# A change to a kernel

A Trainium2 kernel in Tile for eight cores. Each change is traced through the code before it is run; then its result is given, and at the end why.

## The inputs

From the reference program:

~~~python
kernel_name = 'mk_sandwich_d1_jaxref_r8_ecb6a4'
~~~

The reference program's inputs, by name, type and shape, before any split over the cores:

~~~text
L0_attn_x: bfloat16 [16, 256, 256]
L0_attn_in_proj_w: bfloat16 [1288, 256]
L0_attn_conv_w: bfloat16 [768, 4]
L0_attn_conv_b: bfloat16 [768]
L0_attn_dt_bias: bfloat16 [8]
L0_attn_A_log: bfloat16 [8]
L0_attn_D: bfloat16 [8]
L0_attn_norm_w: bfloat16 [512]
L0_attn_out_proj_w: bfloat16 [256, 512]
L0_ffn_gate_w: bfloat16 [64, 256]
L0_ffn_w_gate: bfloat16 [64, 176, 256]
L0_ffn_w_up: bfloat16 [64, 176, 256]
L0_ffn_w_down: bfloat16 [64, 256, 176]
L0_ffn_sh_gate: bfloat16 [352, 256]
L0_ffn_sh_up: bfloat16 [352, 256]
L0_ffn_sh_down: bfloat16 [256, 352]
~~~

## The kernel

This version passes the check below.

~~~python
from contextlib import ExitStack
import concourse.bass as bass
from concourse import mybir
from concourse.kernels.custom_comms import mesh
BF = mybir.dt.bfloat16
F32 = mybir.dt.float32
FP16 = mybir.dt.float16
I16 = mybir.dt.int16
I32 = mybir.dt.int32
U32 = mybir.dt.uint32
AF = mybir.ActivationFunctionType
OP = mybir.AluOpType
AX = mybir.AxisListType
ALLC = ("core_a", "core_b", "hbm")
G8 = [list(range(8))]
EPS = 1e-5
NE = 8
KT = 6
KS = 3
NOV = NE * (KT - KS)
NOV0 = 6
NH = 4
def input_shard_spec():
    return {
        "L0_attn_x": (ALLC, None, None),
        "L0_ffn_w_gate": (ALLC, None, None),
        "L0_ffn_w_up": (ALLC, None, None),
        "L0_ffn_w_down": (ALLC, None, None),
    }
def kernel(tc, ins, outs):
    nc = tc.nc
    V, S, T, P, Y_ = nc.vector, nc.scalar, nc.tensor, nc.gpsimd, nc.sync
    Xd = nc.dram_tensor("Xd", (4096, 256), BF)
    Yd = nc.dram_tensor("Yd", (4096 + 384, 256), BF)
    with tc.sbuf_pool(name="cst", bufs=1) as cst, \
         tc.sbuf_pool(name="wk", bufs=2) as wk, \
         ExitStack() as es_:
        ps_cm = tc.psum_pool(name="ps", bufs=1)
        ps = ps_cm.__enter__()
        at_cm = tc.sbuf_pool(name="at", bufs=1)
        at = at_cm.__enter__()
        nmm = 4
        def pt(shape, dt, tag, bufs):
            return ps.tile(shape, dt, name=tag, tag=tag, bufs=bufs)
        def tp(shape, dt=BF):
            return pt(shape, dt, "tp", 2)
        def mm(shape):
            return pt(shape, F32, "mm", nmm)
        def wtp(shape, dt=BF):
            return pt(shape, dt, "wt", 2)
        x_bf = cst.tile([128, 4, 256], BF, name="x_bf")
        Y_.dma_start(out=x_bf[:], in_=ins["L0_attn_x"][:, :, :].flatten_outer_dims().rearrange("(j p) d -> p j d", p=128))
        win = at.tile([128, 10, 256], BF, name="win")
        wi = ins["L0_attn_in_proj_w"]
        wind = at.tile([8, 256], BF, name="wind")
        cw_b = at.tile([128, 6, 4], BF, name="cw_b")
        cb_b = at.tile([128, 6], BF, name="cb_b")
        nw_b = at.tile([128, 4], BF, name="nw_b")
        hv_b = at.tile([128, 3, 8], BF, name="hv_b")
        with nc.allow_non_contiguous_dma(reason="small vectors"):
            S.dma_start(out=wind[:], in_=wi[1280:1288, :])
            S.dma_start(out=win[:, 8:10, :], in_=wi[1024:1280, :].rearrange("(j p) d -> p j d", p=128))
            for i, nm in enumerate(["L0_attn_dt_bias", "L0_attn_A_log", "L0_attn_D"]):
                Y_.dma_start(out=hv_b[:, i, :], in_=ins[nm][:].partition_broadcast(128))
            S.dma_start(out=win[:, 4:8, :], in_=wi[512:1024, :].rearrange("(j p) d -> p j d", p=128))
            S.dma_start(out=cw_b[:], in_=ins["L0_attn_conv_w"][:, :].rearrange("(j p) k -> p j k", p=128))
            Y_.dma_start(out=cb_b[:], in_=ins["L0_attn_conv_b"][:].rearrange("(j p) -> p j", p=128))
            S.dma_start(out=win[:, 0:4, :], in_=wi[0:512, :].rearrange("(j p) d -> p j d", p=128))
            Y_.dma_start(out=nw_b[:], in_=ins["L0_attn_norm_w"][:].rearrange("(j p) -> p j", p=128))
        nhalf = cst.tile([128, 8], F32, name="nhalf")
        V.memset(nhalf[:], -0.5)
        S.preload_act_table_set("natural_log_exp_and_others")
        def iota(dst, pattern, base=0, cm=0):
            P.iota(dst, pattern=pattern, base=base, channel_multiplier=cm, allow_small_or_imprecise_dtypes=True)
        cmp_ = cst.tile([128, 128], FP16, name="cmp_")
        iota(cmp_[:], [[1, 128]], 0, -1)
        ident_t = cst.tile([128, 128], BF, name="ident_t")
        P.tensor_scalar(ident_t[:], cmp_[:], 0.0, None, op0=OP.is_equal)
        ident = ident_t[:]
        uext_t = cst.tile([128, 256], BF, name="uext_t")
        P.tensor_scalar(uext_t[:, 0:128], cmp_[:], 0.0, None, op0=OP.is_ge)
        V.memset(uext_t[:, 128:256], 1.0)
        uext = uext_t[:]
        triu = uext_t[:, 0:128]
        onesm = uext_t[:, 128:256]
        trilS_t = cst.tile([128, 128], BF, name="trilS_t")
        P.tensor_scalar(trilS_t[:], cmp_[:], 0.0, None, op0=OP.is_lt)
        trilS = trilS_t[:]
        def late_consts():
            triuSh = cst.tile([128, 256], FP16, name="triuSh")
            V.tensor_scalar(triuSh[:, 0:128], cmp_[:], 0.0, -1.0, op0=OP.is_le, op1=OP.mult)
            V.memset(triuSh[:, 128:256], 1.0)
            c_reset = cst.tile([128, 256], F32, name="c_reset")
            iota(c_reset[:], [[0, 8], [1, 32]])
            V.tensor_scalar(c_reset[:], c_reset[:], 0.0, None, op0=OP.is_gt)
            c_lo = cst.tile([128, 1024], I16, name="c_lo")
            iota(c_lo[:], [[1, 32], [0, 32]])
            c_hi = cst.tile([128, 768], I16, name="c_hi")
            iota(c_hi[:], [[1, 24], [0, 32]], -32)
            c_tid = cst.tile([128, 32], FP16, name="c_tid")
            iota(c_tid[:], [[512, 8], [1, 4]], -2048, 4)
            c_sel = cst.tile([32, 512], FP16, name="c_sel")
            iota(c_sel[:], [[-32, 4], [1, 128]], 0, -1)
            V.tensor_scalar(c_sel[:], c_sel[:], 0.0, None, op0=OP.is_equal)
            c_iota_s = cst.tile([128, 6], F32, name="c_iota_s")
            iota(c_iota_s[:], [[128, 6]], 0, 1)
            c_dummy = cst.tile([128, 6], F32, name="c_dummy")
            iota(c_dummy[:, 0:3], [[128, 3]], 4096, 1)
            iota(c_dummy[:, 3:6], [[0, 3]], 4096, 1)
            c_thr = cst.tile([128, 3], F32, name="c_thr")
            iota(c_thr[:], [[128, 3]], 384, 0)
            c_kk = cst.tile([128, 24], F32, name="c_kk")
            iota(c_kk[:], [[0, 8], [1, 3]])
            c_oi = cst.tile([128, 576], BF, name="c_oi")
            iota(c_oi[:], [[1, 24], [0, 24]])
            c_ev = cst.tile([128, 24], BF, name="c_ev")
            iota(c_ev[:], [[1, 8], [0, 3]])
            c_q = cst.tile([128, 24], BF, name="c_q")
            iota(c_q[:], [[1, 24]], -24)
            return triuSh, c_reset, c_lo, c_hi, c_tid, c_sel, c_iota_s, c_dummy, c_thr, c_kk, c_oi, c_ev, c_q
        def ln_stats(src, n, name):
            mv = wk.tile([128, n, 2], F32, name=f"mv_{name}")
            for j in range(n):
                st = wk.tile([128, 6], F32, name=f"st_{name}")
                V.bn_stats(out=st[:], in_=src(j))
                V.bn_aggr(out=mv[:, j, :], in_=st[:])
            return mv
        def rstd_of(var_ap, n, name):
            t = wk.tile([128, n], F32, name=f"rt_{name}")
            V.tensor_scalar(t[:], var_ap, EPS, None, op0=OP.add)
            r = wk.tile([128, n], F32, name=f"rs_{name}")
            P.tensor_tensor(r[:], t[:], nhalf[:, 0:n], op=OP.pow)
            return r
        epst = cst.tile([128, 1], F32, name="epst")
        V.memset(epst[:], EPS)
        def rstd_act(var_ap, n, name, bias=None):
            t = wk.tile([128, n], F32, name=f"rt_{name}")
            S.activation(t[:], var_ap, AF.Ln, bias=epst[:] if bias is None else bias)
            r = wk.tile([128, n], F32, name=f"rs_{name}")
            S.activation(r[:], t[:], AF.Exp, scale=-0.5)
            return r
        xnT = at.tile([128, 2, 512], BF, name="xnT")
        mv1 = ln_stats(lambda j: x_bf[:, j, :], 4, "l1")
        r1 = rstd_of(mv1[:, :, 1], 4, "l1")
        for j in range(4):
            xn = at.tile([128, 256], BF, name="xn", bufs=2)
            xn_i = V.tensor_scalar(xn[:], x_bf[:, j, :], mv1[:, j, 0:1], r1[:, j:j + 1], op0=OP.subtract, op1=OP.mult)
            t = tp([128, 2, 128])
            for kh in range(2):
                T.transpose(t[:, kh, :], xn[:, kh * 128:(kh + 1) * 128], ident)
            (V.tensor_copy if j % 2 else S.copy)(xnT[:, :, j * 128:(j + 1) * 128], t[:])
        def late(ins_):
            tc.add_manual_dep(ins_.ins, xn_i.ins.name, mybir.DependencyInfo(mybir.DependencyClass.Sync, mybir.DependencyReason.DATA), reason="later loads wait until the first ones are in use")
        wo = at.tile([128, 2, 512], BF, name="wo")
        late(Y_.dma_start(out=wo[:], in_=ins["L0_attn_out_proj_w"][:, :].rearrange("(j p) e -> p j e", p=128)))
        gw = cst.tile([64, 256], BF, name="gw")
        late(Y_.dma_start(out=gw[:], in_=ins["L0_ffn_gate_w"][:, :]))
        wgn = cst.tile([88, 8, 2, 256], BF, name="wgn")
        wun = cst.tile([88, 8, 2, 256], BF, name="wun")
        wdn = cst.tile([128, 8, 2, 176], BF, name="wdn")
        late(Y_.dma_start(out=wgn[:], in_=ins["L0_ffn_w_gate"][:, :, :].rearrange("e (a p) d -> p e a d", p=88)))
        late(Y_.dma_start(out=wun[:], in_=ins["L0_ffn_w_up"][:, :, :].rearrange("e (a p) d -> p e a d", p=88)))
        late(Y_.dma_start(out=wdn[:], in_=ins["L0_ffn_w_down"][:, :, :].rearrange("e (a p) f -> p e a f", p=128)))
        sgu = cst.tile([88, 2, 4, 256], BF, name="sgu")
        late(Y_.dma_start(out=sgu[:, 0], in_=ins["L0_ffn_sh_gate"][:, :].rearrange("(j p) d -> p j d", p=88)))
        late(Y_.dma_start(out=sgu[:, 1], in_=ins["L0_ffn_sh_up"][:, :].rearrange("(j p) d -> p j d", p=88)))
        sd = cst.tile([128, 2, 352], BF, name="sd")
        late(Y_.dma_start(out=sd[:], in_=ins["L0_ffn_sh_down"][:, :].rearrange("(j p) f -> p j f", p=128)))
        zt = cst.tile([128, 256], BF, name="zt")
        V.memset(zt[:], 0.0)
        late(Y_.dma_start(out=Yd[:, :].rearrange("(p j) d -> p j d", p=128), in_=zt[:].unsqueeze(1).to_broadcast([128, 35, 256])))
        winT = at.tile([128, 2, 1288], BF, name="winT")
        t = wtp([128, 2, 8])
        for kh in range(2):
            T.transpose(t[:, kh, :], wind[:, kh * 128:(kh + 1) * 128], ident[0:8, 0:8])
        V.tensor_copy(winT[:, :, 1280:1288], t[:])
        def win_t(a, copy):
            t = wtp([128, 2, 2, 128])
            for u in range(2):
                for kh in range(2):
                    T.transpose(t[:, kh, u, :], win[:, a + u, kh * 128:(kh + 1) * 128], ident)
            copy(winT[:, :, a * 128:(a + 2) * 128], t[:].rearrange("p k u c -> p k (u c)"))
        cwf = at.tile([128, 6, 4], F32, name="cwf")
        cbf = at.tile([128, 6], F32, name="cbf")
        hvf = at.tile([128, 3, 8], F32, name="hvf")
        nwf = at.tile([128, 4], F32, name="nwf")
        Dc = at.tile([128, 4], F32, name="Dc")
        with tc.issue_after(xn_i.ins):
            V.tensor_copy(hvf[:], hv_b[:])
        aneg = at.tile([128, 8], F32, name="aneg", bufs=2)
        S.activation(aneg[:], hvf[:, 1, :], AF.Exp)
        m = mm([128, 4, 8])
        for j in range(4):
            for kh in range(2):
                T.matmul(m[:, j, :], xnT[:, kh, j * 128:(j + 1) * 128], winT[:, kh, 1280:1288], start=kh == 0, stop=kh == 1)
        dtv = at.tile([128, 4, 8], F32, name="dtv")
        V.tensor_tensor(dtv[:], m[:], hvf[:, 0, :].unsqueeze(1).to_broadcast([128, 4, 8]), op=OP.add)
        dab = at.tile([128, 4, 8], F32, name="dab")
        V.scalar_tensor_tensor(dab[:], dtv[:], -1.0, dtv[:], op0=OP.mult, op1=OP.min)
        S.activation(dab[:], dab[:], AF.Exp)
        S.activation(dab[:], dab[:], AF.Ln, bias=1.0)
        dt_ = at.tile([128, 4, 8], F32, name="dt_")
        V.scalar_tensor_tensor(dt_[:], dtv[:], 0.0, dab[:], op0=OP.max, op1=OP.add)
        dA = at.tile([128, 4, 8], F32, name="dA")
        V.scalar_tensor_tensor(dA[:], dt_[:], -1.0, aneg[:].unsqueeze(1).to_broadcast([128, 4, 8]), op0=OP.mult, op1=OP.mult)
        dAb = at.tile([128, 4, 8], BF, name="dAb")
        V.tensor_copy(dAb[:], dA[:])
        triD = at.tile([128, 4, 8, 128], BF, name="triD")
        for j in range(4):
            for h in range(8):
                (P if h % 2 else V).tensor_scalar(triD[:, j, h, :], trilS, dA[:, j, h:h + 1], 1.0, op0=OP.mult, op1=OP.mult)
        win_t(8, S.copy)
        with tc.issue_after(xn_i.ins):
            V.tensor_copy(cwf[:], cw_b[:])
            V.tensor_copy(cbf[:], cb_b[:])
            V.tensor_copy(nwf[:], nw_b[:])
            hd = hvf[:, 2, :].rearrange("p (t a) -> p t a", a=2)
            V.tensor_copy(Dc[0:64, :], hd[0:64, :, 0])
            V.tensor_copy(Dc[64:128, :], hd[64:128, :, 1])
        xbc = at.tile([128, 6, 2, 260], BF, name="xbc")
        V.memset(xbc[:, :, :, 0:3], 0.0)
        xcv = at.tile([128, 6, 512], BF, name="xcv")
        diag = at.tile([128, 4, 4, 128], BF, name="diag")
        def in_proj(c, copy):
            m = mm([128, 512])
            for kh in range(2):
                T.matmul(m[:], winT[:, kh, 512 + c * 128:512 + (c + 1) * 128], xnT[:, kh, :], start=kh == 0, stop=kh == 1)
            copy(xbc[:, c, :, 3:259], m[:].rearrange("p (b l) -> p b l", b=2))
        def conv_pe(c, dslot):
            for k in range(4):
                V.tensor_scalar(diag[:, dslot, k, :], ident, cwf[:, c, k:k + 1], None, op0=OP.mult)
            m2 = mm([128, 512])
            for k in range(4):
                T.matmul(m2[:].rearrange("p (b l) -> p b l", b=2), diag[:, dslot, k, :], xbc[:, c, :, k:k + 256], start=k == 0, stop=k == 3)
            return m2
        def conv_v(c, E):
            acc = at.tile([128, 512], F32, name="acc", bufs=3)
            av = acc[:].rearrange("p (b l) -> p b l", b=2)
            E.tensor_scalar(av, xbc[:, c, :, 0:256], cwf[:, c, 0:1], 1.0, op0=OP.mult, op1=OP.mult)
            for k in range(1, 4):
                E.scalar_tensor_tensor(av, xbc[:, c, :, k:k + 256], cwf[:, c, k:k + 1], av, op0=OP.mult, op1=OP.add)
            return acc
        win_t(4, V.tensor_copy)
        win_t(6, S.copy)
        in_proj(4, V.tensor_copy)
        in_proj(5, S.copy)
        in_proj(1, V.tensor_copy)
        in_proj(2, V.tensor_copy)
        M0s, M1s = [], []
        for b in range(2):
            t0, t1 = 2 * b, 2 * b + 1
            M0 = at.tile([128, 8, 256], BF, name="M0", bufs=2)
            M1 = at.tile([128, 8, 128], BF, name="M1", bufs=2)
            M0s.append(M0)
            M1s.append(M1)
            for hp in range(4):
                d = mm([128, 2, 256])
                for a in range(2):
                    h = 2 * hp + a
                    T.matmul(d[:, a, 0:128], triD[:, t0, h, :], triu, start=True, stop=True)
                    T.matmul(d[:, a, 128:256], triD[:, t0, h, :], onesm, start=True, stop=False)
                    T.matmul(d[:, a, 128:256], dAb[:, t1, h:h + 1].to_broadcast([128, 128]), triu, start=False, stop=True)
                S.activation(M0[:, 2 * hp:2 * hp + 2, :], d[:], AF.Exp)
            for hq in range(2):
                d = mm([128, 4, 128])
                for a in range(4):
                    T.matmul(d[:, a, :], triD[:, t1, 4 * hq + a, :], triu, start=True, stop=True)
                last_exp = S.activation(M1[:, 4 * hq:4 * hq + 4, :], d[:], AF.Exp)
        a1 = conv_v(1, V)
        a2 = conv_v(2, V)
        def silu(out, src, **kw):
            with tc.issue_after(last_exp.ins):
                S.activation(out, src, AF.Silu, **kw)
        for c, sl in ((4, 0), (5, 1)):
            m2 = conv_pe(c, sl)
            silu(xcv[:, c, :], m2[:], bias=cbf[:, c:c + 1])
        in_proj(3, S.copy)
        a3 = conv_pe(3, 3)
        silu(xcv[:, 3, :], a3[:], bias=cbf[:, 3:4])
        in_proj(0, S.copy)
        m0 = conv_pe(0, 2)
        silu(xcv[:, 1, :], a1[:], bias=cbf[:, 1:2])
        silu(xcv[:, 0, :], m0[:], bias=cbf[:, 0:1])
        cbms = []
        for b in range(2):
            t0, t1 = 2 * b, 2 * b + 1
            m = mm([128, 384])
            T.matmul(m[:, 0:256], xcv[:, 4, t0 * 128:t0 * 128 + 128], xcv[:, 5, t0 * 128:t0 * 128 + 256], start=True, stop=True)
            T.matmul(m[:, 256:384], xcv[:, 4, t1 * 128:t1 * 128 + 128], xcv[:, 5, t1 * 128:t1 * 128 + 128], start=True, stop=True)
            cbm = at.tile([128, 384], BF, name="cbm", bufs=2)
            V.tensor_tensor(cbm[:, 0:256], m[:, 0:256], uext, op=OP.mult)
            V.tensor_tensor(cbm[:, 256:384], m[:, 256:384], triu, op=OP.mult)
            cbms.append(cbm)
        silu(xcv[:, 2, :], a2[:], bias=cbf[:, 2:3])
        for b in range(2):
            cbm, M0, M1 = cbms[b], M0s[b], M1s[b]
            for hp in range(4):
                V.tensor_tensor(M0[:, 2 * hp:2 * hp + 2, :], M0[:, 2 * hp:2 * hp + 2, :], cbm[:, 0:256].unsqueeze(1).to_broadcast([128, 2, 256]), op=OP.mult)
            for hq in range(2):
                P.tensor_tensor(M1[:, 4 * hq:4 * hq + 4, :], M1[:, 4 * hq:4 * hq + 4, :], cbm[:, 256:384].unsqueeze(1).to_broadcast([128, 4, 128]), op=OP.mult)
        win_t(0, V.tensor_copy)
        win_t(2, V.tensor_copy)
        sz = at.tile([128, 4, 512], BF, name="sz")
        for c in range(4):
            m = mm([128, 512])
            for kh in range(2):
                T.matmul(m[:], winT[:, kh, c * 128:(c + 1) * 128], xnT[:, kh, :], start=kh == 0, stop=kh == 1)
            silu(sz[:, c, :], m[:])
        Xs = at.tile([128, 4, 512], BF, name="Xs")
        for j in range(4):
            t = tp([128, 4, 128])
            for c in range(4):
                T.transpose(t[:, c, :], xcv[:, c, j * 128:(j + 1) * 128], ident)
            V.tensor_tensor(Xs[:, j, :].rearrange("p (h d) -> p h d", h=8), t[:].rearrange("p c (a d) -> p (c a) d", a=2), dt_[:, j, :].unsqueeze(2).to_broadcast([128, 8, 64]), op=OP.mult)
        triuSh, c_reset, c_lo, c_hi, c_tid, c_sel, c_iota_s, c_dummy, c_thr, c_kk, c_oi, c_ev, c_q = late_consts()
        woT = at.tile([128, 4, 256], BF, name="woT")
        yg = at.tile([128, 4, 512], BF, name="yg")
        sq = at.tile([128, 4, 512], BF, name="sq")
        for b in range(2):
            t0, t1 = 2 * b, 2 * b + 1
            M0, M1 = M0s[b], M1s[b]
            for ht in range(4):
                y = mm([128, 256])
                for a in range(2):
                    h = 2 * ht + a
                    yo = y[64 * a:64 * a + 64, :]
                    T.matmul(yo[:, 0:128], Xs[:, t0, h * 64:h * 64 + 64], M0[:, h, 0:128], start=True, stop=True)
                    T.matmul(yo[:, 128:256], Xs[:, t0, h * 64:h * 64 + 64], M0[:, h, 128:256], start=True, stop=False)
                    T.matmul(yo[:, 128:256], Xs[:, t1, h * 64:h * 64 + 64], M1[:, h, :], start=False, stop=True)
                sl = slice(b * 256, b * 256 + 256)
                u = at.tile([128, 256], BF, name="u", bufs=2)
                V.scalar_tensor_tensor(u[:], xcv[:, ht, sl], Dc[:, ht:ht + 1], y[:], op0=OP.mult, op1=OP.add)
                V.tensor_tensor(yg[:, ht, sl], u[:], sz[:, ht, sl], op=OP.mult)
                last_sq = S.activation(sq[:, ht, sl], yg[:, ht, sl], AF.Square)
        with tc.issue_after(last_sq.ins):
            S.preload_act_table_set("natural_log_exp_and_others")
        for c in range(2):
            t = wtp([128, 2, 2, 128])
            for e in range(2):
                for dh in range(2):
                    T.transpose(t[:, e, dh, :], wo[:, dh, (2 * c + e) * 128:(2 * c + e + 1) * 128], ident)
            for e in range(2):
                V.tensor_scalar(woT[:, 2 * c + e, :], t[:, e, :, :].rearrange("p a b -> p (a b)"), nwf[:, 2 * c + e:2 * c + e + 1], None, op0=OP.mult)
        ssp = mm([128, 4])
        for j in range(4):
            for c in range(4):
                T.matmul(ssp[:, j:j + 1], sq[:, c, j * 128:j * 128 + 128], onesm[:, 0:1], start=c == 0, stop=c == 3)
        q = at.tile([128, 4], F32, name="q")
        V.tensor_scalar(q[:], ssp[:], EPS / 512.0, EPS * EPS, op0=OP.mult, op1=OP.add)
        x1 = cst.tile([128, 4, 256], F32, name="x1")
        x1s = cst.tile([128, 4, 256], F32, name="x1s")
        nms = cst.tile([128, 4], F32, name="nms")
        xn2 = cst.tile([128, 4, 256], BF, name="xn2")
        xn2T = cst.tile([128, 2, 512], BF, name="xn2T")
        for jp in range(2):
            o = mm([128, 2, 256])
            for jj in range(2):
                j = 2 * jp + jj
                for c in range(4):
                    last_mm = T.matmul(o[:, jj, :], yg[:, c, j * 128:j * 128 + 128], woT[:, c, :], start=c == 0, stop=c == 3)
            mvo = ln_stats(lambda jj: o[:, jj, :], 2, "o")
            sc = wk.tile([128, 2], F32, name="sc")
            V.tensor_tensor(sc[:], mvo[:, :, 1], q[:, 2 * jp:2 * jp + 2], op=OP.add)
            S.activation(sc[:], sc[:], AF.Ln)
            S.activation(sc[:], sc[:], AF.Exp, scale=-0.5)
            for jj in range(2):
                j = 2 * jp + jj
                V.scalar_tensor_tensor(x1s[:, j, :], o[:, jj, :], sc[:, jj:jj + 1], x_bf[:, j, :], op0=OP.mult, op1=OP.add)
            mv = ln_stats(lambda jj: x1s[:, 2 * jp + jj, :], 2, "l2")
            r2 = rstd_act(mv[:, :, 1], 2, "l2")
            for jj in range(2):
                j = 2 * jp + jj
                V.tensor_scalar(xn2[:, j, :], x1s[:, j, :], mv[:, jj, 0:1], r2[:, jj:jj + 1], op0=OP.subtract, op1=OP.mult)
                t = tp([128, 2, 128])
                for kh in range(2):
                    T.transpose(t[:, kh, :], xn2[:, j, kh * 128:(kh + 1) * 128], ident)
                (V.tensor_copy if j % 2 else S.copy)(xn2T[:, :, j * 128:(j + 1) * 128], t[:])
            V.scalar_tensor_tensor(nms[:, 2 * jp:2 * jp + 2], mvo[:, :, 0], -1.0, sc[:], op0=OP.mult, op1=OP.mult)
        gwT = cst.tile([128, 2, 64], BF, name="gwT")
        t = wtp([128, 2, 64])
        for kh in range(2):
            T.transpose(t[:, kh, :], gw[:, kh * 128:(kh + 1) * 128], ident[0:64, 0:64])
        V.tensor_copy(gwT[:], t[:])
        lg = mm([128, 4, 64])
        for j in range(4):
            for kh in range(2):
                T.matmul(lg[:, j, :], xn2T[:, kh, j * 128:j * 128 + 128], gwT[:, kh, :], start=kh == 0, stop=kh == 1)
        m8 = wk.tile([128, 4, 8], F32, name="m8")
        for j in range(4):
            V.max(out=m8[:, j, :], in_=lg[:, j, :])
        ex = wk.tile([128, 4, 64], F32, name="ex")
        msk = wk.tile([128, 4, 64], F32, name="msk")
        e6 = wk.tile([128, 4, 6], F32, name="e6")
        V.tensor_tensor(e6[:], m8[:, :, 0:6], m8[:, :, 0:1].to_broadcast([128, 4, 6]), op=OP.subtract)
        gate_e6 = S.activation(e6[:], e6[:], AF.Exp)
        V.tensor_tensor(ex[:], lg[:], m8[:, :, 0:1].to_broadcast([128, 4, 64]), op=OP.subtract)
        with tc.issue_after(gate_e6.ins):
            last_gate = S.activation(ex[:], ex[:], AF.Exp)
        with tc.issue_after(last_gate.ins):
            S.preload_act_table(AF.Silu)
        V.tensor_tensor(msk[:], lg[:], m8[:, :, 5:6].to_broadcast([128, 4, 64]), op=OP.is_ge)
        sall = wk.tile([128, 4], F32, name="sall")
        s6 = wk.tile([128, 4], F32, name="s6")
        V.tensor_reduce(s6[:], e6[:], axis=AX.X, op=OP.add)
        V.tensor_reduce(sall[:], ex[:], axis=AX.X, op=OP.add)
        den = wk.tile([128, 4], F32, name="den")
        V.scalar_tensor_tensor(den[:], sall[:], 1e-20, s6[:], op0=OP.mult, op1=OP.add)
        V.reciprocal(den[:], den[:])
        gsend = cst.tile([128, 8, 4, 8], FP16, name="gsend")
        for j in range(4):
            V.scalar_tensor_tensor(gsend[:, :, j, :], ex[:, j, :].rearrange("p (s e) -> p s e", s=8), den[:, j:j + 1], msk[:, j, :].rearrange("p (s e) -> p s e", s=8), op0=OP.mult, op1=OP.mult)
        grecv = cst.tile([128, 8, 4, 8], FP16, name="grecv")
        xdv = Xd[:, :].rearrange("(r p j) d -> p r (j d)", r=8, p=128)
        grv = grecv[:].rearrange("p r j e -> p r (j e)")
        with tc.collective(replica_groups=G8, shared_outs=[grv, xdv], sems=2) as cc:
            s0, s1 = cc.sems
            i0 = cc.remote_dma_broadcast_einops(grv, gsend[:].rearrange("p s j e -> p s (j e)"), remote_sem=s0, rearrange="R P S F -> S P R F")
            i1 = cc.remote_dma_broadcast_einops(xdv, xn2[:].rearrange("p j d -> p (j d)"), remote_sem=s1, repeat="R p f -> S p R f")
            cc.wait_inc(s0, i0, acquire=[grv])
            cc.wait_inc(s1, i1, acquire=[xdv])
        wgu = cst.tile([128, 8, 2, 352], BF, name="wgu")
        wdT = cst.tile([88, 8, 2, 256], BF, name="wdT")
        after_attn = tc.issue_after(last_mm.ins)
        after_attn.__enter__()
        for e in range(8):
            t = wtp([128, 2, 352])
            for g, w in enumerate((wgn, wun)):
                for a in range(2):
                    for kh in range(2):
                        T.transpose(t[:, kh, g * 176 + a * 88:g * 176 + a * 88 + 88], w[:, e, a, kh * 128:(kh + 1) * 128], ident[0:88, 0:88])
            S.copy(wgu[:, e], t[:])
            t = wtp([88, 2, 256])
            for ft in range(2):
                for dh in range(2):
                    T.transpose(t[:, ft, dh * 128:(dh + 1) * 128], wdn[:, e, dh, ft * 88:(ft + 1) * 88], ident)
            S.copy(wdT[:, e], t[:])
        after_attn.__exit__(None, None, None)
        for j in range(4):
            S.activation(x1[:, j, :], x1s[:, j, :], AF.Identity, bias=nms[:, j:j + 1])
        sguT = cst.tile([128, 2, 2, 352], BF, name="sguT")
        sdT = cst.tile([88, 4, 256], BF, name="sdT")
        def shared_t(g):
            if g < 2:
                t = pt([128, 2, 352], BF, "mm", nmm)
                for a in range(4):
                    for kh in range(2):
                        T.transpose(t[:, kh, a * 88:a * 88 + 88], sgu[:, g, a, kh * 128:(kh + 1) * 128], ident[0:88, 0:88])
                S.copy(sguT[:, g], t[:])
                return
            t = pt([88, 4, 256], BF, "mm", nmm)
            for ft in range(4):
                for dh in range(2):
                    T.transpose(t[:, ft, dh * 128:(dh + 1) * 128], sd[:, dh, ft * 88:(ft + 1) * 88], ident)
            S.copy(sdT[:], t[:])
        ysh = cst.tile([128, 4, 256], F32, name="ysh")
        hsT = cst.tile([88, 4, 512], BF, name="hsT")
        def shared_up(f):
            g = mm([88, 512])
            for kh in range(2):
                T.matmul(g[:], sguT[:, 0, kh, f * 88:f * 88 + 88], xn2T[:, kh, :], start=kh == 0, stop=kh == 1)
            u = mm([88, 512])
            for kh in range(2):
                T.matmul(u[:], sguT[:, 1, kh, f * 88:f * 88 + 88], xn2T[:, kh, :], start=kh == 0, stop=kh == 1)
            sg = mo.tile([88, 512], BF, name="sg", bufs=2)
            S.activation(sg[:], g[:], AF.Silu)
            V.tensor_tensor(hsT[:, f, :], sg[:], u[:], op=OP.mult)
        def shared_down(jp):
            o = mm([128, 2, 256])
            for jj in range(2):
                for f in range(4):
                    T.matmul(o[:, jj, :], hsT[:, f, (2 * jp + jj) * 128:(2 * jp + jj + 1) * 128], sdT[:, f, :], start=f == 0, stop=f == 3)
            S.copy(ysh[:, 2 * jp:2 * jp + 2, :], o[:])
        at_cm.__exit__(None, None, None)
        ps_cm.__exit__(None, None, None)
        ps = es_.enter_context(tc.psum_pool(name="psm", bufs=1, reuse_waits="tile"))
        nmm = 2
        mo = es_.enter_context(tc.sbuf_pool(name="mo", bufs=1, reuse_waits="tile"))
        mk = cst.tile([128, 8, 32], FP16, name="mk")
        V.tensor_scalar(mk[:].rearrange("p e (r j) -> p e r j", r=8), grecv[:].rearrange("p r j e -> p e r j"), 0.0, None, op0=OP.is_gt)
        gm = cst.tile([128, 8, 32], FP16, name="gm")
        S.copy(gm[:].rearrange("p e (r j) -> p e r j", r=8), grecv[:].rearrange("p r j e -> p e r j"))
        mkf = mk[:].rearrange("p e j -> p (e j)")
        pf = mm([128, 2, 256])
        T.matmul(pf[:, 1, :], triuSh[:, 128:256], mkf, start=True, stop=True)
        T.matmul(pf[:, 0, :], triuSh[:, 0:128], mkf, start=True, stop=True)
        inc = cst.tile([128, 8, 32], F32, name="inc")
        V.tensor_tensor_scan(inc[:].rearrange("p e j -> p (e j)"), c_reset[:], pf[:, 1, :], 0.0, op0=OP.mult, op1=OP.add)
        pos = mo.tile([128, 256], F32, name="pos")
        V.tensor_tensor(pos[:], pf[:, 0, :], inc[:].rearrange("p e j -> p (e j)"), op=OP.add)
        posi = mo.tile([128, 256], I32, name="posi")
        V.scalar_tensor_tensor(posi[:], pos[:], -1024.0, mkf, op0=OP.add, op1=OP.mult)
        lohi32 = mo.tile([128, 2, 256], I32, name="lohi32")
        V.tensor_scalar(lohi32[:, 1], posi[:], 5, None, op0=OP.arith_shift_right)
        V.tensor_scalar(lohi32[:, 0], posi[:], 31, None, op0=OP.bitwise_and)
        lohi = cst.tile([128, 2, 8, 32], I16, name="lohi")
        V.tensor_copy(lohi[:].rearrange("p a e j -> p a (e j)"), lohi32[:])
        wsl = cst.tile([128, 8, 6], F32, name="wsl")
        gid = cst.tile([128, 8, 6], I32, name="gid")
        sid = cst.tile([128, 8, 6], I32, name="sid")
        pk = cst.tile([128, 3, 25], I32, name="pk")
        P.memset(pk[:, :, 24:25], 0)
        V.tensor_copy(pk[:, 1, 24:25], c_dummy[:, 0:1])
        oei = cst.tile([128, 49], I32, name="oei")
        def build(e):
            phi = mo.tile([128, 24, 32], FP16, name="phi", bufs=2)
            V.tensor_tensor(phi[:], lohi[:, 1, e, :].unsqueeze(1).to_broadcast([128, 24, 32]), c_hi[:].rearrange("p (a j) -> p a j", a=24), op=OP.is_equal)
            plo = mo.tile([128, 32, 32], FP16, name="plo", bufs=2)
            V.tensor_tensor(plo[:], lohi[:, 0, e, :].unsqueeze(1).to_broadcast([128, 32, 32]), c_lo[:].rearrange("p (a j) -> p a j", a=32), op=OP.is_equal)
            vv = mo.tile([128, 2, 24, 32], FP16, name="vv", bufs=2)
            V.tensor_tensor(vv[:, 0], phi[:], c_tid[:].unsqueeze(1).to_broadcast([128, 24, 32]), op=OP.mult)
            V.tensor_tensor(vv[:, 1], phi[:], gm[:, e, :].unsqueeze(1).to_broadcast([128, 24, 32]), op=OP.mult)
            lb = pt([128, 64], F32, "wt", 1)
            lp = lb[0:32, 0:48]
            for J in range(32):
                T.matmul(lp, plo[:, :, J], vv[:, :, :, J].rearrange("p v h -> p (v h)"), start=J == 0, stop=J == 31)
            ls = mo.tile([32, 48], FP16, name="ls", bufs=2)
            V.tensor_copy(ls[:], lp)
            l2 = lb[:, 48:60]
            lsv = ls[:].rearrange("p (v k q) -> p v k q", v=2, q=4)
            for qq in range(4):
                T.matmul(l2.rearrange("p (v k) -> p v k", v=2), c_sel[:, qq * 128:(qq + 1) * 128], lsv[:, :, :, qq], start=qq == 0, stop=qq == 3)
            V.tensor_scalar(gid[:, e, :], l2[:, 0:6], 2048.0, None, op0=OP.add)
            V.tensor_copy(wsl[:, e, :], l2[:, 6:12])
            srel = mo.tile([128, 6], F32, name="srel", bufs=2)
            V.scalar_tensor_tensor(srel[:], l2[:, 0:6], 2048.0, c_dummy[:], op0=OP.add, op1=OP.subtract)
            val = mo.tile([128, 6], F32, name="val", bufs=2)
            V.tensor_scalar(val[:], c_iota_s[:], inc[:, e, 31:32], None, op0=OP.is_lt)
            V.tensor_tensor(srel[:], srel[:], val[:], op=OP.mult)
            V.tensor_tensor(sid[:, e, :], srel[:], c_dummy[:], op=OP.add)
            S.copy(pk[:, 0, 3 * e:3 * e + 3], gid[:, e, 3:6])
            S.copy(pk[:, 1, 3 * e:3 * e + 3], sid[:, e, 3:6])
            S.copy(pk[:, 2, 3 * e:3 * e + 3].bitcast(F32), wsl[:, e, 3:6])
        def number_overflow():
            ntot = inc[:, :, 31]
            og = mo.tile([128, 8, 3], F32, name="og")
            V.tensor_tensor(og[:], ntot.unsqueeze(2).to_broadcast([128, 8, 3]), c_thr[:].unsqueeze(1).to_broadcast([128, 8, 3]), op=OP.is_gt)
            ovt = mo.tile([128, 8], F32, name="ovt")
            V.tensor_reduce(ovt[:], og[:], axis=AX.X, op=OP.add)
            ovi = mo.tile([128, 8], F32, name="ovi")
            one8 = mo.tile([128, 8], F32, name="one8")
            V.memset(one8[:], 1.0)
            V.tensor_tensor_scan(ovi[:], one8[:], ovt[:], 0.0, op0=OP.mult, op1=OP.add)
            ovx = mo.tile([128, 8], F32, name="ovx")
            V.tensor_tensor(ovx[:], ovi[:], ovt[:], op=OP.subtract)
            oix = mo.tile([128, 8, 3], F32, name="oix")
            V.tensor_tensor(oix[:], c_kk[:].rearrange("p (e k) -> p e k", k=3), ovx[:].unsqueeze(2).to_broadcast([128, 8, 3]), op=OP.add)
            V.scalar_tensor_tensor(oix[:], oix[:], 1.0, og[:], op0=OP.add, op1=OP.mult)
            oib = mo.tile([128, 24], BF, name="oib")
            V.tensor_scalar(oib[:], oix[:].rearrange("p e k -> p (e k)"), -1.0, None, op0=OP.add)
            osel = mo.tile([128, 24, 24], BF, name="osel")
            V.tensor_tensor(osel[:], oib[:].unsqueeze(1).to_broadcast([128, 24, 24]), c_oi[:].rearrange("p (i q) -> p i q", i=24), op=OP.is_equal)
            oe = mo.tile([128, 49], F32, name="oe")
            for i, c in enumerate((c_ev, c_q)):
                otmp = mo.tile([128, 24, 24], BF, name="otmp")
                V.tensor_tensor(otmp[:], osel[:], c[:].unsqueeze(1).to_broadcast([128, 24, 24]), op=OP.mult)
                V.tensor_reduce(oe[:, 24 * i:24 * i + 24], otmp[:], axis=AX.X, op=OP.add)
            V.tensor_scalar(oe[:, 24:48], oe[:, 24:48], 24.0, None, op0=OP.add)
            V.tensor_copy(oe[:, 48:49], ovi[:, 7:8])
            V.tensor_copy(oei[:], oe[:])
        def gather(gidx):
            gx = mo.tile([128, 256], BF, name="gx", bufs=10)
            P.indirect_dma_start(out=gx[:], out_offset=None, in_=Xd[:, :], in_offset=bass.IndirectOffsetOnAxis(ap=gidx.bitcast(U32), axis=0), bounds_check=4095, oob_is_err=False)
            return gx
        last_tr = [None]
        def compute(gx, wcol, wg_ap, wd_ap, i):
            t = tp([128, 2, 128])
            for kh in range(2):
                T.transpose(t[:, kh, :], gx[:, kh * 128:(kh + 1) * 128], ident)
            xT = mo.tile([128, 2, 128], BF, name="xT", bufs=3)
            V.tensor_copy(xT[:], t[:])
            gu = mm([128, 352])
            for kh in range(2):
                T.matmul(gu[:], xT[:, kh, :], wg_ap[:, kh, :], start=kh == 0, stop=kh == 1)
            sg = mo.tile([128, 176], BF, name="sgi", bufs=3)
            S.activation(sg[:], gu[:, 0:176], AF.Silu)
            h = mo.tile([128, 176], BF, name="hh", bufs=3)
            V.tensor_tensor(h[:], sg[:], gu[:, 176:352], op=OP.mult)
            t = pt([88, 2, 128], BF, "tph", 2)
            for ft in range(2):
                last_tr[0] = T.transpose(t[:, ft, :], h[:, ft * 88:(ft + 1) * 88], ident)
            hT = mo.tile([88, 2, 128], BF, name="hT", bufs=3)
            V.tensor_copy(hT[:], t[:])
            eo = pt([128, 256], F32, "eo", 1)
            for ft in range(2):
                T.matmul(eo[:], hT[:, ft, :], wd_ap[:, ft, :], start=ft == 0, stop=ft == 1)
            es = mo.tile([128, 256], BF, name="es", bufs=8)
            S.activation(es[:], eo[:], AF.Copy, scale=wcol)
            return es
        def scatter(es, sidx):
            return P.indirect_dma_start(out=Yd[:, :], out_offset=bass.IndirectOffsetOnAxis(ap=sidx.bitcast(U32), axis=0), in_=es[:], in_offset=None, compute_op=OP.add, oob_is_err=True)
        def ov_load(i):
            sp = [mybir.EngineType.SP]
            qv = nc.values_load(oei[0:1, 24 + i:25 + i], engines=sp, min_val=0, max_val=24)
            pko = mo.tile([128, 3], I32, name="pko", bufs=8)
            Y_.dma_start(out=pko[:], in_=pk[:, :, bass.ds(qv, 1)].rearrange("p a b -> p (a b)"))
            ev = nc.values_load(oei[0:1, i:i + 1], engines=sp, min_val=0, max_val=7)
            wg = mo.tile([128, 1, 704], BF, name="wgs", bufs=3)
            Y_.dma_start(out=wg[:], in_=wgu[:, bass.ds(ev, 1)].rearrange("p e k c -> p e (k c)"))
            wd = mo.tile([88, 1, 512], BF, name="wds", bufs=3)
            Y_.dma_start(out=wd[:], in_=wdT[:, bass.ds(ev, 1)].rearrange("p e k c -> p e (k c)"))
            return pko, wg[:, 0].rearrange("p (k c) -> p k c", k=2), wd[:, 0].rearrange("p (k c) -> p k c", k=2)
        ovl = {}
        def g_of(it):
            kind, a, k = it
            if kind == "b":
                return gather(gid[:, a, k:k + 1])
            ovl[a] = ov_load(a)
            return gather(ovl[a][0][:, 0:1])
        def c_of(it, gx, i):
            kind, a, k = it
            if kind == "b":
                return compute(gx, wsl[:, a, k:k + 1], wgu[:, a], wdT[:, a], i)
            pko, wg, wd = ovl[a]
            return compute(gx, pko[:, 2:3].bitcast(F32), wg, wd, i)
        def s_of(it, es):
            kind, a, k = it
            return scatter(es, sid[:, a, k:k + 1] if kind == "b" else ovl[a][0][:, 1:2])
        def ov_item(i):
            it = ("o", i, 0)
            s_of(it, c_of(it, g_of(it), i))
        base = [[("b", e, k) for k in range(KS)] for e in range(NE)]
        ovs = [[("o", i, 0)] for i in range(NOV0)]
        stages = base[0:4] + [ovs[0], ovs[1], base[4], ovs[2], ovs[3], base[5], ovs[4], ovs[5], base[6], base[7]]
        shared = [lambda g=g: shared_t(g) for g in range(3)] + [lambda f=f: shared_up(f) for f in range(4)] + [lambda jp=jp: shared_down(jp) for jp in range(2)]
        order = [it for st in stages for it in st]
        built = set()
        def need(it):
            if it[0] == "b" and it[1] not in built:
                built.add(it[1])
                build(it[1])
            if it[0] == "o" and "o" not in built:
                built.add("o")
                for e in range(NE):
                    if e not in built:
                        built.add(e)
                        build(e)
        with tc.manual_schedule(engines={mybir.EngineType.Pool}):
            LEAD = 6
            gq = {}
            nxt = 0
            def issue(n):
                nonlocal nxt
                for _ in range(n):
                    if nxt < len(order):
                        need(order[nxt])
                        gq[order[nxt]] = g_of(order[nxt])
                        nxt += 1
            issue(LEAD)
            number_overflow()
            for si, st in enumerate(stages):
                for e in range(2 * si + 2, min(NE, 2 * si + 4)):
                    need(("b", e, 0))
                if 3 <= si < 12:
                    with tc.issue_after(last_tr[0].ins):
                        shared[si - 3]()
                ess = [c_of(it, gq[it], i) for i, it in enumerate(st)]
                done = []
                for it, es in zip(st, ess):
                    sc_i = s_of(it, es)
                    for o in done:
                        tc.declare_no_dep(sc_i.ins, o.ins, reason="tiles of one expert add to distinct rows")
                    done.append(sc_i)
                issue(3 if si < 3 else 2)
        nov = nc.values_load(oei[0:1, 48:49], min_val=0, max_val=24)
        with tc.If(nov > NOV0):
            for i in range(NOV0, 8):
                ov_item(i)
            with tc.If(nov > 8):
                for i in range(8, 12):
                    ov_item(i)
                with tc.If(nov > 12):
                    for i in range(12, NOV):
                        ov_item(i)
        S.preload_act_table_set("natural_log_exp_and_others")
        JH = 4 // NH
        HD = JH * 256
        ydv = Yd[0:4096, :].rearrange("(s p j) d -> p s j d", s=8, p=128)
        yall = [mo.tile([128, 8, HD], BF, name=f"yall{h}") for h in range(NH)]
        with tc.collective(replica_groups=G8, shared_outs=[y[:] for y in yall], sems=NH) as cc:
            incs = []
            for h in range(NH):
                incs.append(cc.remote_dma_broadcast_einops(yall[h][:], ydv[:, :, h * JH:(h + 1) * JH, :].rearrange("p s j d -> p s (j d)"), remote_sem=cc.sems[h], rearrange="R P S F -> S P R F"))
            for h in range(NH):
                cc.wait_inc(cc.sems[h], incs[h], acquire=[yall[h][:]])
        fin = [cst.tile([128, JH, 256], BF, name=f"fin{h}") for h in range(NH)]
        for h in range(NH):
            m = mm([128, HD])
            for r in range(8):
                T.matmul(m[:], ident, yall[h][:, r, :], start=r == 0, stop=r == 7)
            f = mo.tile([128, JH, 256], F32, name="f", bufs=2)
            V.tensor_tensor(f[:].rearrange("p a d -> p (a d)"), m[:], ysh[:, JH * h:JH * h + JH, :].rearrange("p a d -> p (a d)"), op=OP.add)
            mv = ln_stats(lambda jj: f[:, jj, :], JH, "f")
            r3 = rstd_act(mv[:, :, 1], JH, "f")
            for jj in range(JH):
                V.tensor_scalar(f[:, jj, :], f[:, jj, :], mv[:, jj, 0:1], r3[:, jj:jj + 1], op0=OP.subtract, op1=OP.mult)
                V.tensor_tensor(fin[h][:, jj, :], f[:, jj, :], x1[:, JH * h + jj, :], op=OP.add)
        out = outs[0][:, :, :].flatten_outer_dims().rearrange("(r j p) d -> p r j d", r=8, p=128)
        oall = [mo.tile([128, 8, HD], BF, name=f"oall{h}") for h in range(NH)]
        with tc.collective(replica_groups=G8, shared_outs=[o[:] for o in oall], sems=NH) as cc:
            incs = []
            for h in range(NH):
                incs.append(cc.remote_dma_broadcast_einops(oall[h][:], fin[h][:].rearrange("p j d -> p (j d)"), remote_sem=cc.sems[h], repeat="R p f -> S p R f"))
            for h in range(NH):
                cc.wait_inc(cc.sems[h], incs[h], acquire=[oall[h][:]])
        for h in range(NH):
            ov = oall[h][:].rearrange("p r (j d) -> p r j d", j=JH)
            for j in range(JH):
                (Y_ if h % 2 == 0 else S).dma_start(out=out[:, :, h * JH + j, :], in_=ov[:, :, j, :])
~~~

## The check

Each version is built for the chip and then run in the instruction-level simulator with its race detector on. The run must end, and the outputs must be finite and agree with the reference within bounds. A version can fail by a data race, a semaphore race, a deadlock, NaN or inf, wrong values, a read of memory that it has not written, or a refusal by the build. The simulator fills memory that was never written with NaN and refuses most reads of bytes that still belong to an earlier tile. Tile gives a tile its slot at its first write; tiles of one tag take their slots in the order in which the code first writes them, while other ready work may be reordered; a deadlock over slots is found when the kernel is built. The race detector takes semaphore waits and drains, with what follows from them, as order. Queue order serves between TensorE's matmuls and transposes, except in the row-tile case below; on another engine it does not order a compute instruction's write after an earlier compute instruction's read, whatever the distance. It also counts as data races, when nothing orders them, two engines on one PSUM bank and 32-partition quadrant, reads included; two matmuls from different row tiles of one tiling mode into one bank and quadrant; and two Pool instructions in which different Q7 cores both read or both write the same 16 partitions, the cores being counted from each operand's start partition. A wait on an engine's compute instruction covers its earlier compute instructions. Most reads of SBUF or PSUM bytes last written under another tensor's name are refused, padding included.

## Change 1, to the kernel above

~~~diff
--- before.py
+++ after.py
@@ -93,14 +93,14 @@
             c_reset = cst.tile([128, 256], F32, name="c_reset")
             iota(c_reset[:], [[0, 8], [1, 32]])
             V.tensor_scalar(c_reset[:], c_reset[:], 0.0, None, op0=OP.is_gt)
-            c_lo = cst.tile([128, 1024], I16, name="c_lo")
-            iota(c_lo[:], [[1, 32], [0, 32]])
-            c_hi = cst.tile([128, 768], I16, name="c_hi")
-            iota(c_hi[:], [[1, 24], [0, 32]], -32)
+            c_lo = cst.tile([128, 128], I16, name="c_lo")
+            iota(c_lo[:], [[1, 64], [0, 2]])
+            c_hi = cst.tile([128, 384], I16, name="c_hi")
+            iota(c_hi[:], [[1, 12], [0, 32]], -16)
             c_tid = cst.tile([128, 32], FP16, name="c_tid")
             iota(c_tid[:], [[512, 8], [1, 4]], -2048, 4)
-            c_sel = cst.tile([32, 512], FP16, name="c_sel")
-            iota(c_sel[:], [[-32, 4], [1, 128]], 0, -1)
+            c_sel = cst.tile([128, 512], FP16, name="c_sel")
+            iota(c_sel[:], [[-128, 2], [1, 2], [2, 128]], 0, -1)
             V.tensor_scalar(c_sel[:], c_sel[:], 0.0, None, op0=OP.is_equal)
             c_iota_s = cst.tile([128, 6], F32, name="c_iota_s")
             iota(c_iota_s[:], [[128, 6]], 0, 1)
@@ -209,6 +209,7 @@
         for j in range(4):
             for h in range(8):
                 (P if h % 2 else V).tensor_scalar(triD[:, j, h, :], trilS, dA[:, j, h:h + 1], 1.0, op0=OP.mult, op1=OP.mult)
+        dgD = at.tile([128, 4, 128], BF, name="dgD")
         win_t(8, S.copy)
         with tc.issue_after(xn_i.ins):
             V.tensor_copy(cwf[:], cw_b[:])
@@ -306,6 +307,8 @@
             for kh in range(2):
                 T.matmul(m[:], winT[:, kh, c * 128:(c + 1) * 128], xnT[:, kh, :], start=kh == 0, stop=kh == 1)
             silu(sz[:, c, :], m[:])
+        for c in range(4):
+            P.tensor_scalar(dgD[:, c, :], ident, Dc[:, c:c + 1], 1.0, op0=OP.mult, op1=OP.mult)
         Xs = at.tile([128, 4, 512], BF, name="Xs")
         for j in range(4):
             t = tp([128, 4, 128])
@@ -320,17 +323,15 @@
             t0, t1 = 2 * b, 2 * b + 1
             M0, M1 = M0s[b], M1s[b]
             for ht in range(4):
+                sl = slice(b * 256, b * 256 + 256)
                 y = mm([128, 256])
+                T.matmul(y[:], dgD[:, ht, :], xcv[:, ht, sl], start=True, stop=False)
                 for a in range(2):
                     h = 2 * ht + a
                     yo = y[64 * a:64 * a + 64, :]
-                    T.matmul(yo[:, 0:128], Xs[:, t0, h * 64:h * 64 + 64], M0[:, h, 0:128], start=True, stop=True)
-                    T.matmul(yo[:, 128:256], Xs[:, t0, h * 64:h * 64 + 64], M0[:, h, 128:256], start=True, stop=False)
+                    T.matmul(yo[:, 0:256], Xs[:, t0, h * 64:h * 64 + 64], M0[:, h, 0:256], start=False, stop=False)
                     T.matmul(yo[:, 128:256], Xs[:, t1, h * 64:h * 64 + 64], M1[:, h, :], start=False, stop=True)
-                sl = slice(b * 256, b * 256 + 256)
-                u = at.tile([128, 256], BF, name="u", bufs=2)
-                V.scalar_tensor_tensor(u[:], xcv[:, ht, sl], Dc[:, ht:ht + 1], y[:], op0=OP.mult, op1=OP.add)
-                V.tensor_tensor(yg[:, ht, sl], u[:], sz[:, ht, sl], op=OP.mult)
+                V.tensor_tensor(yg[:, ht, sl], y[:], sz[:, ht, sl], op=OP.mult)
                 last_sq = S.activation(sq[:, ht, sl], yg[:, ht, sl], AF.Square)
         with tc.issue_after(last_sq.ins):
             S.preload_act_table_set("natural_log_exp_and_others")
@@ -490,8 +491,8 @@
         posi = mo.tile([128, 256], I32, name="posi")
         V.scalar_tensor_tensor(posi[:], pos[:], -1024.0, mkf, op0=OP.add, op1=OP.mult)
         lohi32 = mo.tile([128, 2, 256], I32, name="lohi32")
-        V.tensor_scalar(lohi32[:, 1], posi[:], 5, None, op0=OP.arith_shift_right)
-        V.tensor_scalar(lohi32[:, 0], posi[:], 31, None, op0=OP.bitwise_and)
+        V.tensor_scalar(lohi32[:, 1], posi[:], 6, None, op0=OP.arith_shift_right)
+        V.tensor_scalar(lohi32[:, 0], posi[:], 63, None, op0=OP.bitwise_and)
         lohi = cst.tile([128, 2, 8, 32], I16, name="lohi")
         V.tensor_copy(lohi[:].rearrange("p a e j -> p a (e j)"), lohi32[:])
         wsl = cst.tile([128, 8, 6], F32, name="wsl")
@@ -502,23 +503,24 @@
         V.tensor_copy(pk[:, 1, 24:25], c_dummy[:, 0:1])
         oei = cst.tile([128, 49], I32, name="oei")
         def build(e):
-            phi = mo.tile([128, 24, 32], FP16, name="phi", bufs=2)
-            V.tensor_tensor(phi[:], lohi[:, 1, e, :].unsqueeze(1).to_broadcast([128, 24, 32]), c_hi[:].rearrange("p (a j) -> p a j", a=24), op=OP.is_equal)
-            plo = mo.tile([128, 32, 32], FP16, name="plo", bufs=2)
-            V.tensor_tensor(plo[:], lohi[:, 0, e, :].unsqueeze(1).to_broadcast([128, 32, 32]), c_lo[:].rearrange("p (a j) -> p a j", a=32), op=OP.is_equal)
-            vv = mo.tile([128, 2, 24, 32], FP16, name="vv", bufs=2)
-            V.tensor_tensor(vv[:, 0], phi[:], c_tid[:].unsqueeze(1).to_broadcast([128, 24, 32]), op=OP.mult)
-            V.tensor_tensor(vv[:, 1], phi[:], gm[:, e, :].unsqueeze(1).to_broadcast([128, 24, 32]), op=OP.mult)
+            phi = mo.tile([128, 12, 32], FP16, name="phi", bufs=2)
+            V.tensor_tensor(phi[:], lohi[:, 1, e, :].unsqueeze(1).to_broadcast([128, 12, 32]), c_hi[:].rearrange("p (a j) -> p a j", a=12), op=OP.is_equal)
+            plo = mo.tile([128, 16, 64, 2], FP16, name="plo", bufs=2)
+            V.tensor_tensor(plo[:], lohi[:, 0, e, :].rearrange("p (j i) -> p j i", i=2).unsqueeze(2).to_broadcast([128, 16, 64, 2]), c_lo[:].rearrange("p (a i) -> p a i", i=2).unsqueeze(1).to_broadcast([128, 16, 64, 2]), op=OP.is_equal)
+            vv = mo.tile([128, 2, 12, 32], FP16, name="vv", bufs=2)
+            V.tensor_tensor(vv[:, 0], phi[:], c_tid[:].unsqueeze(1).to_broadcast([128, 12, 32]), op=OP.mult)
+            V.tensor_tensor(vv[:, 1], phi[:], gm[:, e, :].unsqueeze(1).to_broadcast([128, 12, 32]), op=OP.mult)
             lb = pt([128, 64], F32, "wt", 1)
-            lp = lb[0:32, 0:48]
-            for J in range(32):
-                T.matmul(lp, plo[:, :, J], vv[:, :, :, J].rearrange("p v h -> p (v h)"), start=J == 0, stop=J == 31)
-            ls = mo.tile([32, 48], FP16, name="ls", bufs=2)
+            lp = lb[:, 0:48]
+            for J in range(0, 32, 2):
+                T.matmul(lp.rearrange("p (j h) -> p j h", j=2), plo[:, J // 2].rearrange("p l i -> p (l i)"), vv[:, :, :, J:J + 2].rearrange("p v h j -> p j (v h)"), start=J == 0, stop=J == 30)
+            ls = mo.tile([128, 48], FP16, name="ls", bufs=2)
             V.tensor_copy(ls[:], lp)
             l2 = lb[:, 48:60]
-            lsv = ls[:].rearrange("p (v k q) -> p v k q", v=2, q=4)
-            for qq in range(4):
-                T.matmul(l2.rearrange("p (v k) -> p v k", v=2), c_sel[:, qq * 128:(qq + 1) * 128], lsv[:, :, :, qq], start=qq == 0, stop=qq == 3)
+            lsv = ls[:].rearrange("p (j v k q) -> p j v k q", j=2, v=2, q=2)
+            for i in range(4):
+                qq, jj = i // 2, i % 2
+                T.matmul(l2.rearrange("p (v k) -> p v k", v=2), c_sel[:, i * 128:(i + 1) * 128], lsv[:, jj, :, :, qq], start=i == 0, stop=i == 3)
             V.tensor_scalar(gid[:, e, :], l2[:, 0:6], 2048.0, None, op0=OP.add)
             V.tensor_copy(wsl[:, e, :], l2[:, 6:12])
             srel = mo.tile([128, 6], F32, name="srel", bufs=2)
@@ -646,14 +648,15 @@
                         gq[order[nxt]] = g_of(order[nxt])
                         nxt += 1
             issue(LEAD)
-            number_overflow()
             for si, st in enumerate(stages):
-                for e in range(2 * si + 2, min(NE, 2 * si + 4)):
-                    need(("b", e, 0))
                 if 3 <= si < 12:
                     with tc.issue_after(last_tr[0].ins):
                         shared[si - 3]()
                 ess = [c_of(it, gq[it], i) for i, it in enumerate(st)]
+                for e in range(2 * si + 2, min(NE, 2 * si + 4)):
+                    need(("b", e, 0))
+                if si == 1:
+                    number_overflow()
                 done = []
                 for it, es in zip(st, ess):
                     sc_i = s_of(it, es)
@@ -671,7 +674,7 @@
                 with tc.If(nov > 12):
                     for i in range(12, NOV):
                         ov_item(i)
-        S.preload_act_table_set("natural_log_exp_and_others")
+        S.preload_act_table(AF.Sqrt)
         JH = 4 // NH
         HD = JH * 256
         ydv = Yd[0:4096, :].rearrange("(s p j) d -> p s j d", s=8, p=128)
@@ -690,7 +693,10 @@
             f = mo.tile([128, JH, 256], F32, name="f", bufs=2)
             V.tensor_tensor(f[:].rearrange("p a d -> p (a d)"), m[:], ysh[:, JH * h:JH * h + JH, :].rearrange("p a d -> p (a d)"), op=OP.add)
             mv = ln_stats(lambda jj: f[:, jj, :], JH, "f")
-            r3 = rstd_act(mv[:, :, 1], JH, "f")
+            sd3 = wk.tile([128, JH], F32, name="sd3")
+            S.activation(sd3[:], mv[:, :, 1], AF.Sqrt, bias=epst[:])
+            r3 = wk.tile([128, JH], F32, name="r3")
+            V.reciprocal(r3[:], sd3[:])
             for jj in range(JH):
                 V.tensor_scalar(f[:, jj, :], f[:, jj, :], mv[:, jj, 0:1], r3[:, jj:jj + 1], op0=OP.subtract, op1=OP.mult)
                 V.tensor_tensor(fin[h][:, jj, :], f[:, jj, :], x1[:, JH * h + jj, :], op=OP.add)
~~~

### Trace

1. Hunks, in order.
 (a) `c_lo` becomes 64 values each doubled, `c_hi` 12 values from -16, and `c_sel` [128, 512] with a three-level iota.
 (b) `dgD` [128, 4, 128] is added in pool `at`.
 (c) Pool fills `dgD` from `ident` and `Dc`.
 (d) The `y` bank (tag `mm`) gains a matmul by `dgD`, two matmuls merge into one over 256 columns, and `u` goes.
 (e) The shift becomes 6 and the mask 63.
 (f) `build`: `phi`/`vv` have 12 buckets, `plo` is [128, 16, 64, 2], `lp` spans 128 partitions, 16 paired matmuls run, and `ls` is [128, 48] FP16.
 (g) Later `build` calls and `number_overflow` move after `compute`.
 (h) The preload becomes Sqrt, and the final rstd is Sqrt plus reciprocal in `sd3`, `r3`.

2. `c_lo`: index 2a+i holds a, for a from 0 to 63. `c_hi` holds -16..-5. A selected slot holds pos-1024, with pos 0..767, so the shift by 6 gives -16..-5. Both ranges agree.

3. `c_sel` value: -128a + b + 2p - m, range -255..255, exact in FP16. It is zero where m = 2p + b - 128a. The weight columns are "p l i -> p (l i)", so m = 2l + i; the match is i = b and l = p - 64a. `i = 2*qq + jj` puts a = qq and b = jj. Slot 128k + p is 64(2k+qq) + l, and `lsv` reads h = 2k + qq. For p=0: qq=0, l=0. For p=127: qq=1, l=63. The selection is right on finite data.

4. Does the pairing add terms the old loop lacked? The weights are tokens J and J+1 (i = 0, 1), and the moving operand is also J and J+1 (j = 0, 1). Output (l, i; j, v, h) with i != j mixes two different tokens. `c_sel` multiplies those rows by 0, which removes them only if they are finite. So their size has to be bounded.

5. Size of the cross terms. `posi` is `(pos - 1024) * mkf`, so an unselected token holds 0. Its hi is 0, in no bucket, but its lo is `0 & 63` = 0, which matches l = 0 in `c_lo`. So `plo` is 1 at l=0 for every unselected token. In the old loop the same J had `vv` = 0 for such a token. Now row (l=0, i=1), column (j=0, v=0, h) sums `c_tid` over all selected tokens of even J in bucket h whose odd neighbour is unselected, which is most of them (about 58 of 64 when 6 of 64 experts are chosen).

6. Which tokens share a bucket? `inc` scans over J = 4r + j, and `triuSh` subtracts the count of partitions >= p, so positions run by column and then by partition. An average expert has 4096*6/64 = 384 tokens, 12 per column. Bucket 0 (64 positions) is columns 0..4 and a few of 5. `c_tid` is 512r + j + 4p - 2048: mean about -1793 for r=0, about -1281 for r=1. Even columns 0, 2, 4: 24*1793 + 12*1281 = 58400; times 0.906 gives about 52900. The odd ones give about 44000.

7. `ls` is FP16, whose largest finite value is 65504. The mean lies below it. The spread: the even share of 64 varies by about 4 to 5 tokens, worth 7000 or so, and the neighbour condition adds about 3000. The limit is then some 1.7 deviations away, a few per cent per expert. All 64 experts over the eight cores have a bucket 0, and full buckets near r=7 have a similar magnitude with positive sign. A heavier expert, with 18 per column, has 36 even tokens of r=0, and about 55000. So an overflow somewhere in the run is likely, though it depends on the drawn data. A middle bucket (r=3 or 4) has small values, and is safe.

8. Consequence: `V.tensor_copy(ls[:], lp)` writes an infinity at m=1 (or m=0). The selecting matmul for that `jj` reads all 128 rows of `lsv[:, jj, :, :, qq]`, and 0 times infinity is NaN on every partition for that k. `gid` and `sid` take it; `wsl` does not, as v=1 sums small gates. The gather and scatter indices are then broken. If the converter clamped instead, zero times a finite value would be harmless; the Trainium skill does not say how an overflowing FP16 cast behaves.

9. The `y` accumulation. The full-width `start=True` matmul clears and then sets all four quadrants of its 256 columns; the halves at 0 and 64 add with `start=False`. The PSUM page of the Trainium skill says a matmul without the first flag adds where the bit is set, and that matmuls write in issue order. All contract over 128 rows, so no row tiles differ. Columns 0:128 never get `stop=True`; the same page gives the last flag no effect on hardware. `V.tensor_tensor(yg, y, sz)` has one PSUM input, which is legal.

10. `dgD`: Pool reads `ident` and `Dc`, both SBUF, with `Dc` fully written by two half copies. The tile dependency orders PE after it. Space in `at`: +1024 bytes for `dgD`, -1024 for `u`. In `mo`: `plo` +4096, `phi` -1536, `vv` -3072. `cst` shrinks.

11. Moved calls: LEAD 6 builds experts 0 and 1; stage 0 builds 2 and 3, then issues items 6..8; stage 1 builds 4 and 5, runs `number_overflow`, issues 9..11; stage 2 builds 6 and 7, then issues item 12, the first overflow load. `oei` and `pk` are written before it in program order. That place is sound.

12. The tail: Sqrt with bias `epst` gives sqrt(var+EPS), and the reciprocal is on Vector; `sd3` and `r3` are written before being read. Accuracy is ample.

13. Weighing: every layout and order closes. The remaining fault is the cross term at l=0, where unselected tokens add up token ids past the FP16 range. The forecast is an infinity in `ls` that turns to NaN in `l2`; a bad scatter index would come only after it. The uncertainty is in the drawn routing and the cast.

Verdict before the run: it produces NaN or inf (chance of passing: 30 in 100).

### Result

The version produced NaN or inf.

~~~text
concourse.bass_interp.WorkerFailure: Worker process crashed during simulation: 1 (exit code 1)
Worker 1 raised bass_rust.NonfiniteError: ls_1065 has 1 nonfinite elements, 0.06510416666666666%
~~~

## Trying a fix

Steps 5 to 8 found this fault. `ls_1065` is `ls` [128, 48], 6144 elements; 4 of them are 0.0651%, reported on worker 1. The FP16 write must keep the discarded cross terms finite; wanted token values lie in -2048..2047 and gates in 0..1, so a clamp there suffices.

~~~diff
--- before.py
+++ after.py
@@ -516,5 +516,5 @@
                 T.matmul(lp.rearrange("p (j h) -> p j h", j=2), plo[:, J // 2].rearrange("p l i -> p (l i)"), vv[:, :, :, J:J + 2].rearrange("p v h j -> p j (v h)"), start=J == 0, stop=J == 30)
             ls = mo.tile([128, 48], FP16, name="ls", bufs=2)
-            V.tensor_copy(ls[:], lp)
+            V.tensor_scalar(ls[:], lp, 2048.0, -2048.0, op0=OP.min, op1=OP.max)
             l2 = lb[:, 48:60]
             lsv = ls[:].rearrange("p (j v k q) -> p j v k q", j=2, v=2, q=2)
~~~

Every element of `ls` now lies in -2048..2048, whatever the routing, so a zero of `c_sel` removes each cross term exactly, while the selected ids and gates pass unchanged. No tile, byte or instruction is added; the one line still has one PSUM input. What remains is a fault hidden behind the stop, such as a race around the moved `build` calls or the `y` accumulation. The traced layouts agree, so passing is likely. Chance of passing: 85 in 100.

The patched version passed the check.

The run confirms that bounding the FP16 write is enough in the simulator; the patched version was not run on a chip. The first try's "4 of them are 0.0651%" is false: the message says "has 1 nonfinite elements", and one is that share of 1536, not of 6144. The clamp cures the fault and gives up nothing of the change. No other copy like it appears. The untouched hunks passed together; none was tested alone.

## Why change 1 failed

A product with zero removes a cross term only while the term is finite, so every value that a narrowing copy keeps for such a product must fit the narrower dtype. That follows from `V.tensor_copy(ls[:], lp)` into FP16, read by the matmul with `c_sel`. The kernel before the change put one column J of tokens, one per partition, into each matmul, so no cross products existed.

The share is taken over 1536 elements, 128·12, which matches the operand `lsv[:, jj, :, :, qq]` of one selecting matmul.

On a chip (not run), an infinity in `ls` would reach `gid` through `c_sel`, as zero times infinity; whether the FP16 write there overflows or clamps is unsettled, and so is the harm.

The trace in hindsight. The forecast before the run was right. Steps 4 to 7 decided it. Step 8's open doubt, whether the cast clamps, is settled for the simulator only: `ls` holds a nonfinite element. Step 7 rested on a guess about the spread of the routing; the message shows that at least one element on worker 1 passed the limit. The NaN in `l2` that step 13 expects next was not reached.

To carry over. When a matmul is packed to serve two token columns at once, bound the cross products that the later selection multiplies by zero: they must fit the narrower dtype they are copied into, since zero does not remove an infinity.
